# A change to a kernel

A Trainium2 kernel in raw Bass. Each change is traced through the code before it is run; then its result is given, and at the end why.

## The inputs

From the reference program:

~~~python
kernel_name = 'mk_gnn_resnorm_d4_gnn_r16_5ad15f'
~~~

The reference program's inputs, by name, type and shape:

~~~text
x: float32 [3125, 128]
src: int32 [103125]
dst: int32 [103125]
edge_weight: float32 [103125]
L0_gnn_Wq: float32 [128, 128]
L0_gnn_bq: float32 [128]
L0_gnn_Wk: float32 [128, 128]
L0_gnn_bk: float32 [128]
L0_gnn_Wv: float32 [128, 128]
L0_gnn_bv: float32 [128]
L0_gnn_Wo: float32 [128, 128]
L0_gnn_bo: float32 [128]
L0_gnn_ln1_g: float32 [128]
L0_gnn_ln1_b: float32 [128]
L0_gnn_W1: float32 [128, 512]
L0_gnn_b1: float32 [512]
L0_gnn_W2: float32 [512, 128]
L0_gnn_b2: float32 [128]
L0_gnn_ln2_g: float32 [128]
L0_gnn_ln2_b: float32 [128]
L1_gnn_W_self: float32 [2, 128, 128]
L1_gnn_b_self: float32 [2, 128]
L1_gnn_W_neigh: float32 [2, 128, 128]
L1_gnn_b_neigh: float32 [2, 128]
L1_gnn_layer_bias: float32 [2, 128]
L1_gnn_W_agg: float32 [128, 128]
L1_gnn_b_agg: float32 [128]
L2_gnn_W1l: float32 [128, 128]
L2_gnn_b1l: float32 [128]
L2_gnn_W1r: float32 [128, 128]
L2_gnn_b1r: float32 [128]
L2_gnn_a1: float32 [4, 32]
L2_gnn_c1: float32 [128]
L2_gnn_g1: float32 [128]
L2_gnn_be1: float32 [128]
L2_gnn_W2l: float32 [128, 128]
L2_gnn_b2l: float32 [128]
L2_gnn_W2r: float32 [128, 128]
L2_gnn_b2r: float32 [128]
L2_gnn_a2: float32 [4, 32]
L2_gnn_c2: float32 [128]
L2_gnn_g2: float32 [128]
L2_gnn_be2: float32 [128]
L2_gnn_W3l: float32 [128, 128]
L2_gnn_b3l: float32 [128]
L2_gnn_W3r: float32 [128, 128]
L2_gnn_b3r: float32 [128]
L2_gnn_a3: float32 [1, 128]
L2_gnn_c3: float32 [128]
L2_gnn_g3: float32 [128]
L2_gnn_be3: float32 [128]
L3_gnn_W: float32 [128, 128]
L3_gnn_b: float32 [128]
L3_gnn_gamma: float32 [128]
L3_gnn_beta: float32 [128]
~~~

## The kernel

This version passes the check below. Parts that the changes do not touch are left out, as marked.

~~~python
from contextlib import ExitStack
import concourse.bass as bass
import concourse.mybir as mybir
F32 = mybir.dt.float32
I32 = mybir.dt.int32
ALU = mybir.AluOpType
ACT = mybir.ActivationFunctionType
BF16 = mybir.dt.bfloat16
X_AXIS = mybir.AxisListType.X
P = 128
N_NODES = 3125
N_EDGES = 103125
D = 128
BLOCKS = -(-N_NODES // P)
GROUP = 4
WIDE = GROUP * D
# ... lines 17 to 33 left out
STEP_COLS = -(-STEPS // P)
# ... lines 35 to 81 left out
LOCALS = 8
# ... lines 83 to 89 left out
        self.sem, self.base = sem, 0
    def at(self, n):
        return n + self.base
    def advance(self, n):
        self.base += n
# ... lines 95 to 115 left out
        self.eng, self.count, self.n = eng, count, 0
# ... lines 117 to 182 left out
        (name, e, after, emit), g = self.ordered["tensor"][at]
# ... lines 184 to 188 left out
        for at in self.of_group[self.groups[-1]]:
# ... lines 190 to 200 left out
def grp(t, g, width=WIDE):
# ... lines 202 to 207 left out
def row_of_nodes(row):
    return row[:, :].rearrange("p (o d) -> p o d", o=1).to_broadcast([P, GROUP, D])
# ... lines 210 to 213 left out
def transpose_steps(B, name, src, dst, after):
    def turn(eng, g):
        for k in range(GROUP):
            c = g * WIDE + k * D
# ... lines 218 to 222 left out
def matmul_step(name, B, parts, after):
    def mm(eng, g):
        for k in range(GROUP):
            c = g * WIDE + k * D
# ... lines 227 to 231 left out
def add_row_step(name, dst, src, row, op, after):
    def f(eng, g):
        r = row[:, :].rearrange("p (o d) -> p o d", o=1).to_broadcast([P, GROUP, D])
        return eng.tensor_tensor(over_groups(grp(dst, g)), over_groups(grp(src, g)), r, op)
    return (name, "vector", after, f)
def add_step(name, dst, a, b, after, op=ALU.add):
    return (name, "vector", after, lambda eng, g: eng.tensor_tensor(grp(dst, g), grp(a, g), grp(b, g), op))
def scale_heads_step(name, dst, src, factor, heads, after):
    n = GROUP * heads
    def f(eng, g):
        s = grp(factor, g, n).rearrange("p (m o) -> p m o", o=1).to_broadcast([P, n, D // heads])
# ... lines 243 to 248 left out
def layernorm_steps(B, name, dst, src, after, gamma=None, beta=None):
    st, mv, rs = B.ln_stats, B.ln_mean_var, B.ln_rstd
    def stats(eng, g):
        for k in range(GROUP):
            ins = eng.bn_stats(st[:, bass.ds((g * GROUP + k) * 6, 6)], src[:, bass.ds(g * WIDE + k * D, D)])
# ... lines 254 to 260 left out
        return eng.activation(grp(rs, g, GROUP), var, ACT.Sqrt, bias=B.eps[:, 0:1])
    def inverse(eng, g):
        return eng.reciprocal(grp(rs, g, GROUP), grp(rs, g, GROUP))
    def block_of(g, k):
        return (bass.ds(g * WIDE + k * D, D), mv[:, bass.ds((g * GROUP + k) * 2, 1)],
# ... lines 266 to 316 left out
        self.B, self.tab, self.dst_f, self.step_f, self.ones = B, tab, dst_f, step_f, ones
# ... lines 318 to 325 left out
        self.before, self.after = B.sb(ctx, "before", [P, P]), B.sb(ctx, "after", [P, P])
# ... lines 327 to 352 left out
def sort_edges_if_needed(B, order):
    nc = B.nc
    tab, keys, counters, placed = order.tab, order.keys, order.counters, order.placed
    flag, before, after, edge_p, zero = order.flag, order.before, order.after, order.edge_p, order.zero
    token, wait_holder = B.count("sort_token").sem, B.count("sort_wait_holder").sem
    moved_in = [B.count(f"sort_moved{j}").sem for j in range(5)]
    with ExitStack() as ctx:
        row_i = B.sb(ctx, "row_i", [P, P], I32)
        row, same, part = (B.sb(ctx, n, [P, P]) for n in ("row", "same", "part"))
# ... lines 362 to 380 left out
        count_steps = [
            dma_step(lambda c: (row_i[:, :], chunk_of("dst", c).to_broadcast([P, P]))),
# ... lines 383 to 388 left out
            ("vector", 1, lambda e, c: e.tensor_scalar(same[:, :], row[:, :], key[:, 0:1], None, ALU.is_equal)),
            tt(part, same, before, ALU.mult), total_of(rank, part),
            tt(part, same, after, ALU.mult), total_of(later, part), total_of(total, same),
# ... lines 392 to 453 left out
class FirstQueries:
    def __init__(self, B, parts_ctx, ctx):
        w = {n: B.ins["L0_gnn_" + n] for n in ("Wq", "Wk", "Wv", "bq", "bk", "bv")}
        self.table = B.dram("kv", [NODES_PAD, 2 * D])
        self.q = q = B.sb(parts_ctx, "q", [P, GROUPS * WIDE], side="right")
        k_, v_, xt = (B.sb(ctx, n, [P, GROUPS * WIDE], side="right") for n in ("k", "v", "xt"))
# ... lines 460 to 462 left out
        before = "xt"
# ... lines 464 to 472 left out
def lay_out_edges(B, queries):
# ... lines 474 to 479 left out
    B.keys = B.dram("keys", [L + 2, 1])
    keys = B.keys.tensor
    flat = {"src": ins["src"], "dst": ins["dst"], "w": ins["edge_weight"]}
    with ExitStack() as ctx:
# ... lines 484 to 501 left out
        local = B.sb(ctx, "local", [P, STEP_COLS, P])
# ... lines 503 to 538 left out
        with nc.Block() as block:
# ... lines 540 to 572 left out
            def _(eng):
# ... lines 574 to 591 left out
                link(eng.tensor_tensor(
                    entered[:, :, :],
                    first_step[:, :].rearrange("p (o b) -> p o b", o=1).to_broadcast([P, STEP_COLS, BLOCKS - 1]),
                    step_f[:, :].rearrange("p (s o) -> p s o", o=1).to_broadcast([P, STEP_COLS, BLOCKS - 1]),
# ... lines 596 to 637 left out
        B.tab = tab
        with nc.Block() as block:
# ... lines 640 to 653 left out
            def _(eng):
                link = Chain(eng, ve)
                eng.tensor_copy(src_f[:, :, :], rows["src"][:, :, :])
                eng.tensor_copy(B.part[:, 0:1], step_f[:, 0:1])
                eng.tensor_scalar(B.part[:, 1:2], step_f[:, 0:1], -1.0, None, ALU.mult)
                eng.memset(B.part[:, 2:3], 1.0)
                base = base_f[:, :].rearrange("p (c o) -> p c o", o=1).to_broadcast([P, STEP_COLS, P])
                link(eng.tensor_tensor(local[:, :, :], rows["dst"][:, :, :], base, ALU.subtract))
                link(eng.tensor_scalar(local_b[:, :, :], local[:, :, :], -1.0, float(P), ALU.max, ALU.min))
                link(eng.tensor_scalar(local[:, :, :], local[:, :, :], -0.5, P - 0.5, ALU.max, ALU.min))
                link(eng.tensor_tensor(key[:, :, :], local[:, :, :], base, ALU.add))
# ... lines 665 to 668 left out
            def _(eng):
                eng.wait_ge(ve.sem, ve.at(3))
                for j, t in enumerate((src_f, local)):
# ... lines 672 to 686 left out
def one_hot(B, eng, dst, step):
    loc = B.edge_local[:, bass.ds(step, GROUP)].rearrange("p (k o) -> p k o", o=1).to_broadcast([P, GROUP, P])
    io = B.iota[:, :].rearrange("p (o n) -> p o n", o=1).to_broadcast([P, GROUP, P])
    return eng.tensor_tensor(dst, io, loc, ALU.is_equal)
# ... lines 691 to 695 left out
        self.B, self.eng = B, eng
# ... lines 697 to 702 left out
        return self.eng.snap(self.regs[at], min_val=0, max_val=(1 << 30) - 1)
# ... lines 704 to 717 left out
        self.lo, self.at, self.w = (B.sb(ctx, n, [P, A_PAD]) for n in ("adj_lo", "adj_at", "adj_w"))
# ... lines 719 to 723 left out
def lay_out_adjacency(B, A, free):
# ... lines 725 to 730 left out
    with ExitStack() as ctx:
# ... lines 732 to 748 left out
        at, lo, dst = (B.sb(ctx, n, [P, A_COLS, P]) for n in ("a_at", "a_lo", "a_dst"))
# ... lines 750 to 825 left out
        with nc.Block() as block:
# ... lines 827 to 836 left out
            def _(eng):
# ... lines 838 to 895 left out
                link(eng.tensor_tensor(dst[:, :, :], rows["dst"][:, :, :], window[:, :].rearrange(
                    "p (c o) -> p c o", o=1).to_broadcast([P, A_COLS, P]), ALU.subtract))
# ... lines 898 to 929 left out
def dot_scores_and_adjacency(B, A, table, heads, queries, logits, loads):
# ... lines 931 to 933 left out
    with ExitStack() as ctx:
        rows = B.sb(ctx, "rows", [P, RING_STEPS * width])
        local = B.sb(ctx, "local_ring", [P, LOCALS, WIDE], BF16)
        off = B.sb(ctx, "off", [P, 2, WIDE], BF16)
        hot_t = B.sb(ctx, "hot_t", [P, 2, WIDE])
        z = B.sb(ctx, "z", [P, 2, WIDE])
        lo = B.sb(ctx, "lo_hot", [P, A_HOTS, A_GROUP, P])
        at = B.sb(ctx, "at_hot", [P, A_HOTS, A_GROUP, SPAN])
# ... lines 942 to 944 left out
        local_in = [B.count(f"local{h}") for h in range(LOCALS // FETCHED)]
        index, off_made, hot_made, asked, zed = (B.count(n) for n in ("index", "off", "hot", "asked", "zed"))
# ... lines 947 to 954 left out
        with nc.Block() as block:
# ... lines 956 to 983 left out
            def _(eng):
# ... lines 985 to 987 left out
                def make_hot_t(n, slot, ring, landed_at):
                    eng.wait_ge(asked.sem, asked.at(1) + n)
                    eng.wait_ge(local_in[ring // FETCHED].sem, landed_at)
                    eng.activation(off[:, slot, :], local[:, ring, :], ACT.Square, bias=B.part[:, 1:2]).then_inc(off_made.sem, 1)
                    eng.wait_ge(off_made.sem, off_made.at(1) + n)
                    eng.activation(hot_t[:, slot, :], off[:, slot, :], ACT.Relu, bias=B.part[:, 2:3], scale=-1.0
                                   ).then_inc(hot_made.sem, 1)
                def fetch(n, slot):
                    eng.dma_start(local[:, slot:slot + FETCHED, :].rearrange("p k w -> p (k w)"),
                                  bass.AP(tensor=B.local_rows.tensor, offset=n * WIDE, ap=[[0, P], [1, FETCHED * WIDE]])
# ... lines 998 to 1040 left out
            def _(eng):
                eng.sem_inc(zed.sem, RING_GROUPS * 2)
                def make_adjacency_hots(n, slot):
                    eng.wait_ge(summed.sem, summed.at(A_PAIRS) + n * A_PAIRS)
                    for k in range(0, A_GROUP, 2):
                        ins = eng.tensor_tensor(at[:, slot, k:k + 2, :],
                                                A.iota[:, :].rearrange("p (o n) -> p o n", o=1).to_broadcast([P, 2, SPAN]),
                                                steps_of(A.at, n, k).to_broadcast([P, 2, SPAN]), ALU.is_equal)
                    ins.then_inc(hots.sem, 1)
                    for k in range(A_GROUP):
                        c = bass.ds(n * A_GROUP + k, 1)
                        ins = eng.tensor_scalar(lo[:, slot, k, :], B.iota[:, :], A.lo[:, c], A.w[:, c], ALU.is_equal, ALU.mult)
# ... lines 1053 to 1069 left out
            def _(eng):
# ... lines 1071 to 1077 left out
                with eng.Fori(0, RING_TURNS) as i:
                    for q in range(RING_GROUPS):
# ... lines 1080 to 1085 left out
                        eng.wait_ge(hot_made.sem, hot_made.at(1) + n)
                        eng.wait_ge(zed.sem, zed.at((RING_GROUPS - 1) * 2) + n * 2)
                        for k in range(GROUP):
                            at_block = blocks.block(fours[q % 2], k) * D
                            ins = eng.matmul(B.ps[:, (q % 2) * 512 + k * D:(q % 2) * 512 + (k + 1) * D],
                                             hot_t[:, q % 2, k * P:(k + 1) * P], queries[:, bass.ds(at_block, D)],
# ... lines 1092 to 1118 left out
        hot_made.advance(STEP_GROUPS + 1)
# ... lines 1120 to 1128 left out
def node_row_steps(B, name, dst, scratch, ones, per_node, after):
    def spread(eng, g):
        for k in range(GROUP):
            ins = eng.activation(scratch[:, g * WIDE + k * P:g * WIDE + (k + 1) * P], B.ident[:, :], ACT.Copy,
# ... lines 1133 to 1145 left out
    def __init__(self, B, ctx, side="left", groups=range(GROUPS)):
        self.B, self.groups = B, list(groups)
# ... lines 1148 to 1162 left out
def adjacency_pass(B, x, pieces, beside=None, then=None):
    nc = B.nc
    loaded, used = pieces.loaded, pieces.used
    with nc.Block() as block:
# ... lines 1167 to 1174 left out
        def _(eng):
            eng.matmul(B.bank(GROUPS - 1), B.zeros[:, 0:P], B.zeros[:, :], start=True, stop=True, skip_group_check=True)
            for n, (g, c) in enumerate(pieces.order):
                eng.wait_ge(loaded[n % RING].sem, loaded[n % RING].at(16 * (n // RING + 1)))
                for h in range(HI_PIECE):
                    b = c * HI_PIECE + h
                    ins = eng.matmul(B.ps[:, g * WIDE:g * WIDE + pieces.width(g) * P], x[:, b * D:(b + 1) * D],
# ... lines 1182 to 1201 left out
class BesideFirstPass:
# ... lines 1203 to 1208 left out
        self.B, self.turned, self.biases, self.loads = B, turned, biases, loads
# ... lines 1210 to 1219 left out
        self.both = B.sb(ctx, "both", [PORTIONS, PORTION])
# ... lines 1221 to 1228 left out
        B = self.B
# ... lines 1230 to 1243 left out
        B, ve, dma, stored = self.B, self.ve, self.dma, self.stored
# ... lines 1245 to 1267 left out
    def vector(self, eng):
        B, ve, dma, pe = self.B, self.ve, self.dma, self.pe
        kr, masks, flag, rows, both = self.kr, self.masks, self.flag, self.rows, self.both
# ... lines 1271 to 1279 left out
        eng.tensor_scalar(self.upper, B.iota[:, :], B.part[:, 0:1], None, ALU.is_ge)
# ... lines 1281 to 1283 left out
        head = kr[:, :, 1:2].to_broadcast([P, STEP_COLS, P])
        tail = kr[:, :, P:P + 1].to_broadcast([P, STEP_COLS, P])
        eng.tensor_tensor(flag[:, 0, :], kr[:, :, 0], kr[:, :, 1], ALU.is_equal)
        link(eng.tensor_tensor(flag[:, 1, :], kr[:, :, 1], kr[:, :, P], ALU.is_equal))
# ... lines 1288 to 1291 left out
        eng.tensor_tensor(masks[:, :, SAME_AT + 1:SAME_AT + P], kr[:, :, 2:P + 1], kr[:, :, 1:P], ALU.is_equal)
        link(eng.tensor_tensor(masks[:, :, FIRST01_AT:FIRST01_AT + P], here, head, ALU.is_equal))
# ... lines 1294 to 1305 left out
        link(eng.tensor_scalar(B.first_hot[:, 0, :], self.bank(2 * P, PORTIONS), B.part[:, 0:1], None, ALU.is_equal))
        link(eng.tensor_scalar(B.first_hot[:, 1, :], B.first_hot[:, 0, :], -1.0, 1.0, ALU.mult, ALU.add))
        eng.wait_ge(dma.sem, dma.at(16 * (STEP_COLS + 1)))
        go, through = self.flag_row[:, 0, :], self.flag_row[:, 1, :]
        each_head = both[:, :].rearrange("p (o s) -> p o s", o=1).to_broadcast([PORTIONS, MOST_HEADS, PORTION])
# ... lines 1311 to 1340 left out
def gat_pass(B, table, heads, att, xt, xl, own, w_r, b_r, make_end):
# ... lines 1342 to 1344 left out
    SUM_BANKS, ASK_BANK, TURN_BANK = 4, 4, 6
    HOTS, MIXES = 4, 4
# ... lines 1347 to 1349 left out
    with ExitStack() as ctx:
        rows = B.sb(ctx, "rows", [P, RING_PORTIONS, PORTION_GROUPS, GROUP * LINE])
        index = B.sb(ctx, "index", [P, RING_PORTIONS, PORTION], I32)
        local = B.sb(ctx, "local_ring", [P, LOCALS, WIDE], BF16)
        hot_t = B.sb(ctx, "hot_t", [P, HOTS, WIDE])
        z = B.sb(ctx, "z", [P, 2, WIDE])
        lg = B.sb(ctx, "logits", [P, RING_PORTIONS, P])
        hot = B.sb(ctx, "vhot", [P, MIXES, WIDE])
        mix = B.sb(ctx, "mix", [P, MIXES, WIDE])
        mask = B.sb(ctx, "mask", [P, RING_PORTIONS, MASK_WIDE])
        row_mask = B.sb(ctx, "row_mask", [1, RING_PORTIONS, ROW_WIDE])
        queries = B.sb(ctx, "xr", [P, GROUPS * WIDE])
# ... lines 1362 to 1373 left out
        local_in = [B.count(f"local{h}") for h in range(LOCALS // FETCHED)]
        masks_in = [B.count(f"masks{h}") for h in range(RING_PORTIONS)]
        asked_index, hot_made, asked, zed, reduced = (
            B.count("gat_" + n) for n in ("index", "hot", "asked", "zed", "reduced"))
        soft, turned, kept, stored = (B.count("gat_" + n) for n in ("soft", "turned", "kept", "stored"))
        hot_v, mixed, used, moved, blank = (B.count("gat_" + n) for n in ("hot_v", "mixed", "used", "moved", "blank"))
        wait_holder = B.count("wait_holder")
        picked = [B.count(f"gat_picked{half}") for half in range(2)]
        end = make_end(z[:, :, :].rearrange("p s w -> p (s w)"), hot)
        targets, of_nodes = (B.count("gat_" + n) for n in ("targets", "of_nodes"))
        NODE_OPS = 5
        def node_op(g, k):
            return g * NODE_OPS + k
        def run_portions(eng, emit):
            with eng.Fori(0, 1):
                emit(0, 0, 0, True, False)
            with eng.Fori(0, 1):
                emit(1, 1, 0, True, True)
            with eng.Fori(0, PORTIONS // RING_PORTIONS) as i:
                emit(i * RING_PORTIONS + 2, 2, i, True, True)
                emit(i * RING_PORTIONS + 3, 0, i + 1, True, True)
                emit(i * RING_PORTIONS + 4, 1, i + 1, True, True)
            emit(PORTIONS, 2, PORTIONS // RING_PORTIONS, False, True)
            emit(PORTIONS + 1, 0, PORTIONS // RING_PORTIONS + 1, False, False)
        def summed(p, q, ahead):
# ... lines 1399 to 1404 stand in the diff
            return ((four // (1 << (shift + 2)) + banks) % SUM_BANKS).with_bounds(min_val=0, max_val=SUM_BANKS - 1) * 512
        def in_portion(t, q):
            return t.rearrange("p (h s) -> p s h", h=heads)[:, q * GROUP:(q + 1) * GROUP, :]
        def by_head(row):
            return row.rearrange("p (h s) -> p h s", h=heads)
        def mask_of(slot, at, n):
            return mask[0:R, slot, at:at + n]
        def row_of(slot, at, n):
            return row_mask[:, slot, at:at + n].rearrange("p (o s) -> p o s", o=1).to_broadcast([1, heads, n])
        def scan_row(slot, at):
            return row_mask[:, slot, at:at + heads * OPEN]
        def flat(t):
            return t[:, :, :].rearrange("p h s -> p (h s)")
        with nc.Block() as block:
            @block.gpsimd
            def _(eng):
                def portion(p, slot, turn, scored, weighed):
                    if not scored:
                        return
                    eng.wait_ge(asked_index.sem, asked_index.at(1) + p)
                    for q in range(PORTION_GROUPS):
                        eng.wait_ge(mixed.sem, mixed.at(1 + q) + p * PORTION_GROUPS)
                        eng.sem_inc(wait_holder.sem, 1)
# ... lines 1428 to 1438 left out
            def _(eng):
                eng.sem_inc(stored.sem, 16 * RING_PORTIONS)
                def fetch(n, ring):
                    if not (isinstance(n, int) and n < LOCALS):
                        eng.wait_ge(hot_made.sem, hot_made.at(FETCHED - LOCALS) + n)
                    eng.dma_start(local[:, ring:ring + FETCHED, :].rearrange("p k w -> p (k w)"),
                                  bass.AP(tensor=B.local_rows.tensor, offset=n * WIDE, ap=[[0, P], [1, FETCHED * WIDE]])
# ... lines 1446 to 1474 left out
            def _(eng):
                def ask(p, slot):
                    eng.activation(index[:, slot, :], B.edge_src[:, bass.ds(p * PORTION, PORTION)], ACT.Copy).then_inc(asked_index.sem, 1)
                def make_hot(v, m):
# ... lines 1479 to 1484 left out
                    eng.activation(hot[:, v % MIXES, :], hot[:, v % MIXES, :], ACT.Relu, bias=B.part[:, 2:3], scale=-4.0).then_inc(hot_v.sem, 1)
# ... lines 1486 to 1525 left out
                eng.wait_ge(blank.sem, blank.at(1))
                moved_blocks = [BlockRegisters(B, eng, PORTION_GROUPS) for h in range(RING_PORTIONS)]
                run_portions(eng, portion)
                last = (GROUPS - 1) % SUM_BANKS * 512
                eng.activation(B.sums[:, GROUPS * WIDE:(GROUPS + 1) * WIDE], B.ps[:, last:last + WIDE], ACT.Copy).then_inc(moved.sem, 1)
                for regs in moved_blocks:
                    regs.free()
                end.scalar(eng)
            @block.vector
            def _(eng):
                first_block = [eng.alloc_register(f"first{B.fresh()}") for h in range(RING_PORTIONS)]
                eng.memset(kept_max[:, :, :, :, :], 0.0)
                if R < P:
                    eng.memset(lg[:, :, :], 0.0)
                    eng.memset(carry_row[:, :, :], 0.0)
                    for t in (top, ex, total, run, scans):
                        eng.memset(t[:, :], 0.0)
                eng.memset(ones[:, :], 1.0)
                eng.memset(row_b[:, :, PORTION:OPEN], -BIG)
                eng.memset(row_f[:, :, 0:1], -BIG)
                eng.memset(sum_before[:, :], 0.0).then_inc(blank.sem, 1)
                eng.wait_ge(blank.sem, blank.at(1))
                eng.sem_inc(soft.sem, OPS)
                eng.sem_inc(zed.sem, 1)
# ... lines 1550 to 1556 stand in the diff
                    def link(ins):
                        soft_n[0] += 1
                        ins.then_inc(soft.sem, 1)
                        eng.wait_ge(soft.sem, soft.at(soft_n[0]) + p * OPS)
                    def turned_at(k):
                        eng.wait_ge(turned.sem, turned.at(k - TURNED) + p * TURNED)
                    def kept_at(k):
                        eng.wait_ge(kept.sem, kept.at(k - KEPT) + p * KEPT)
                    def scan_maxima():
                        kept_at(1)
                        eng.wait_ge(masks_in[other].sem, masks_in[other].at(16 * (heads + 1))
                                    + (turn if slot else turn - 1) * (16 * (heads + 1)))
                        reset = mask_of(other, RESET_AT, P + 1)
                        link(eng.tensor_tensor_scan(scans[0:R, 0:P], reset[:, 0:P], lt[0:R, :], -BIG, ALU.add, ALU.max))
                        link(eng.tensor_tensor_scan(backwards(scans[0:R, P:2 * P]), backwards(reset[:, 1:P + 1]),
                                                    backwards(scans[0:R, 0:P]), -BIG, ALU.add, ALU.max))
                    def take_ends():
                        turned_at(2)
                        bank = turned_in(1)
                        link(eng.tensor_copy(row_f[:, :, 1:OPEN], by_head(bank[0:1, 0:R])))
                        link(eng.tensor_copy(row_b[:, :, 0:PORTION], by_head(bank[0:1, P:P + R])))
                    def carry_maxima():
                        link(eng.tensor_tensor_scan(flat(open_f), scan_row(other, FWD_AT), flat(row_f), -BIG, ALU.add, ALU.max))
# ... lines 1580 to 1605 left out
                    def rescale():
# ... lines 1607 to 1616 left out
                        link(eng.tensor_tensor(sums, sums, scale[:, :].rearrange("p (h o) -> p h o", o=1).to_broadcast([P, heads, dim]),
                                               ALU.mult))
                    def add_totals():
                        link(eng.scalar_tensor_tensor(out=total[0:R, :], in0=mask_of(other, FIRST01_AT, P), scalar=carry[0:R, 2:3],
                                                      in1=run[0:R, :], op0=ALU.mult, op1=ALU.add))
                        assert soft_n[0] == OPS
                    def weigh(v, m, of):
                        eng.wait_ge(used.sem, used.at(1) + m)
                        weights = in_portion(alpha[:, :], v).rearrange("p s (h o) -> p s h o", o=1)
                        for k in range(0, GROUP, GROUP // 2):
                            half = slice(k, k + GROUP // 2)
                            ins = eng.tensor_tensor(over_groups(mix[:, v % MIXES, :])[:, half, :].rearrange("p k (h d) -> p k h d", h=heads),
                                                    lined(rows[:, of, v, :])[:, half, 0:D].rearrange("p k (h d) -> p k h d", h=heads),
                                                    weights[:, half, :, :].to_broadcast([P, GROUP // 2, heads, dim]), ALU.mult)
                        ins.then_inc(mixed.sem, 1)
                    early = {1: take_ends, 2: take_carry, 4: rescale}
                    late = (scan_maxima, carry_maxima, maxima, carry_sums, add_totals)
                    for q in range(PORTION_GROUPS):
                        n = p * PORTION_GROUPS + q
                        zz = z[:, q % 2, :]
                        if scored:
                            here = landed[slot * PORTION_GROUPS + q]
                            eng.wait_ge(asked.sem, asked.at(3) + n)
# ... lines 1640 to 1646 stand in the diff
                            ins.then_inc(reduced.sem, 1)
                        if weighed and q in early:
                            early[q]()
                        if scored:
                            eng.wait_ge(reduced.sem, reduced.at(2 * q + 1) + p * SCORED)
                            eng.tensor_reduce(in_portion(lg[:, slot, 0:R], q), zz.rearrange("p (k h d) -> p k h d", k=GROUP, h=heads),
                                              X_AXIS, ALU.add).then_inc(reduced.sem, 1)
                        if scored and q == PORTION_GROUPS - 1:
                            eng.wait_ge(reduced.sem, reduced.at(2 * PORTION_GROUPS) + p * SCORED)
                            all_logits = lg[:, slot, 0:R].rearrange("p (h q k) -> p q k h", h=heads, k=GROUP)
                            linear = rows[:, slot, :, :].rearrange("p q (k c) -> p q k c", c=LINE)[:, :, :, D:D + heads]
                            eng.tensor_tensor(all_logits, all_logits, linear, ALU.add).then_inc(reduced.sem, 1)
                        if weighed and q < len(late):
                            late[q]()
                        if summed(p, q, 1):
                            back = 1 if q + 1 >= BEHIND - PORTION_GROUPS else 2
                            weigh((q + 1 - BEHIND) % PORTION_GROUPS, p * PORTION_GROUPS + (q + 1 - BEHIND), (slot - back) % RING_PORTIONS)
                        if weighed and q == 2:
                            scan_sums()
                        if scored:
                            at = (q + 3) % LOCALS
                            eng.wait_ge(asked.sem, asked.at(2) + n)
                            make_hot_t(n + 3, at, local_in[at // FETCHED].at(16 * ((q + 3) // LOCALS + 1)) + p * 16)
                def node_targets():
                    done = [0]
                    def link(ins):
                        done[0] += 1
                        ins.then_inc(of_nodes.sem, 1)
                        eng.wait_ge(of_nodes.sem, of_nodes.at(done[0]))
                    row = b_r[:, :].rearrange("p (o d) -> p o d", o=1).to_broadcast([P, GROUP, D])
                    a = att[:, :].rearrange("p (o d) -> p o d", o=1).to_broadcast([P, GROUP, D])
                    for g in range(GROUPS):
                        x, zz = grp(queries, g), z[:, g % 2, :]
                        eng.wait_ge(targets.sem, targets.at(g + 1))
                        link(eng.tensor_tensor(over_groups(x), over_groups(B.bank(ASK_BANK + g % 4)), row, ALU.add))
                        link(eng.tensor_tensor(over_groups(zz), over_groups(x), row_part(xl, g), ALU.add))
                        link(eng.scalar_tensor_tensor(out=over_groups(zz), in0=over_groups(zz), scalar=0.0, in1=a, op0=ALU.max, op1=ALU.mult))
                        mine = grp(own, g, GROUP * heads)
                        link(eng.tensor_reduce(mine, zz.rearrange("p (m d) -> p m d", d=dim), X_AXIS, ALU.add))
                        mine = mine.rearrange("p (k h) -> p k h", h=heads)
# ... lines 1687 to 1692 stand in the diff
                for r in first_block:
                    eng.free_register(r)
                eng.wait_ge(moved.sem, moved.at(STEP_GROUPS + 3))
                end.vector(eng)
            @block.tensor
            def _(eng):
                eng.sem_inc(asked.sem, 2)
                eng.sem_inc(used.sem, MIXES)
                eng.sem_inc(moved.sem, 2)
                for g in range(GROUPS):
                    if g >= 4:
                        eng.wait_ge(of_nodes.sem, of_nodes.at(node_op(g - 4, 1)))
                    for k in range(GROUP):
                        c = g * WIDE + k * D
                        ins = eng.matmul(B.bank(ASK_BANK + g % 4)[:, k * D:(k + 1) * D], xt[:, c:c + D], w_r[:, :], start=True, stop=True)
                    ins.then_inc(targets.sem, 1)
                for b in range(SUM_BANKS):
                    eng.matmul(B.bank(b), B.zeros[:, 0:P], B.zeros[:, :], start=True, stop=True, skip_group_check=True)
                blocks = BlockRegisters(B, eng, RING_PORTIONS * PORTION_GROUPS)
                def ask(n, slot, four):
                    at = (ASK_BANK + slot % 2) * 512
                    eng.wait_ge(hot_made.sem, hot_made.at(1) + n)
                    for k in range(GROUP):
                        at_block = blocks.block(four, k) * D
                        ins = eng.matmul(B.ps[:, at + k * D:at + (k + 1) * D], hot_t[:, slot, k * P:(k + 1) * P],
                                         queries[:, bass.ds(at_block, D)], start=True, stop=True)
                    ins.then_inc(asked.sem, 1)
                def portion(p, slot, turn, scored, weighed):
# ... lines 1721 to 1724 left out
                    def turn_logits():
                        at = (TURN_BANK + 0 % 2) * 512
                        eng.wait_ge(reduced.sem, reduced.at(0) + p * SCORED)
                        eng.transpose(B.ps[:, at:at + P], lg[:, (slot - 1) % RING_PORTIONS, :], B.ident[:, :]).then_inc(turned.sem, 1)
                    def turn_ends():
                        at = (TURN_BANK + 1 % 2) * 512
# ... lines 1731 to 1733 left out
                    def turn_carry():
                        at = (TURN_BANK + 2 % 2) * 512
# ... lines 1736 to 1738 left out
                    def turn_weights():
                        at = (TURN_BANK + 3 % 2) * 512
# ... lines 1741 to 1743 left out
                    def turn_sums():
                        at = (TURN_BANK + 4 % 2) * 512
# ... lines 1746 to 1749 left out
                    def turn_totals():
                        at = (TURN_BANK + 5 % 2) * 512
# ... lines 1752 to 1776 left out
                    for q in range(PORTION_GROUPS):
# ... lines 1778 to 1784 left out
                        if scored:
                            eng.wait_ge(zed.sem, zed.at(1) + n)
                            ask(n + 1, (q + 1) % HOTS, next_of[q])
# ... lines 1788 to 1792 left out
                eng.wait_ge(blank.sem, blank.at(1))
                with eng.Fori(0, 1):
                    ask(0, 0, blocks.load(0, 1, 0)[0])
                run_portions(eng, portion)
                blocks.free()
                end.tensor(eng)
        for t in range(RING_PORTIONS):
            turns = len(range(t, PORTIONS, RING_PORTIONS))
            masks_in[t].advance(16 * (heads + 1) * turns)
            for q in range(PORTION_GROUPS):
                landed[t * PORTION_GROUPS + q].advance(16 * GROUP * turns)
        for h, c in enumerate(local_in):
            c.advance(16 * len(range(h * FETCHED, ASKED_FOR, LOCALS)))
        asked_index.advance(PORTIONS + 2)
        hot_made.advance(ASKED_FOR)
        asked.advance(STEP_GROUPS + 3)
        zed.advance(STEP_GROUPS + 1)
        reduced.advance(SCORED * PORTIONS)
        soft.advance(OPS * (PORTIONS + 1))
        turned.advance(TURNED * PORTIONS)
        kept.advance(KEPT * PORTIONS)
        stored.advance(16 * (RING_PORTIONS + PORTIONS))
        hot_v.advance(2 * STEP_GROUPS)
# ... lines 1816 to 1822 stand in the diff
class LastWeights:
    LINKS = 11
    def __init__(self, B, ctx, heads, own):
        self.B, self.heads, self.own = B, heads, own
        self.we, self.ws, self.top, self.tot, self.new = (
            B.sb(ctx, n, [P, BLOCKS_PAD * heads]) for n in ("we", "ws", "top", "tot", "new"))
        self.none = B.sb(ctx, "none", [P, BLOCKS_PAD])
        self.picked = [B.count(f"gat_picked{half}") for half in range(2)]
        self.small, self.exps = B.count("gat_small"), B.count("gat_exps")
    def sync(self, eng):
        pass
    def tensor(self, eng):
        pass
    def scalar(self, eng):
        eng.wait_ge(self.small.sem, self.small.at(6))
        eng.activation(self.we[:, :], self.we[:, :], ACT.Exp)
        eng.activation(self.ws[:, :], self.ws[:, :], ACT.Exp).then_inc(self.exps.sem, 1)
    def vector(self, eng):
        B, heads, own = self.B, self.heads, self.own
        we, ws, top, tot, new, none = self.we, self.ws, self.top, self.tot, self.new, self.none
        link = Chain(eng, self.small)
        def by_node(t):
            return t[:, :].rearrange("p (b h) -> p b h", h=heads)
        eng.tensor_scalar(none[:, :], B.degree[:, :], 0.5, -BIG, ALU.is_lt, ALU.mult)
        for half, (lo, hi) in enumerate(((0, HALVES[0][1] * GROUP), (HALVES[1][0] * GROUP, BLOCKS))):
            eng.wait_ge(self.picked[half].sem, self.picked[half].at(16 * (hi - lo)))
            has = B.has_edges[:, lo:hi].rearrange("p (b o) -> p b o", o=1).to_broadcast([P, hi - lo, heads])
            eng.tensor_tensor(B.extra_sums[:, lo:hi, 0:heads], B.got[:, lo:hi, 0, 0:heads], has, ALU.mult)
            link(eng.tensor_tensor(B.extra_sums[:, lo:hi, heads:2 * heads], B.got[:, lo:hi, 1, 0:heads], has, ALU.mult))
        link(eng.tensor_tensor(by_node(top), extras(B, heads, 2 * heads),
                               none[:, :].rearrange("p (b o) -> p b o", o=1).to_broadcast([P, BLOCKS_PAD, heads]), ALU.add))
# ... lines 1854 to 1868 left out
class NextTable:
    SMALL = 9
    def __init__(self, B, scratch, products, wt, following, heads, own, next_heads, xl, h, table):
        self.B, self.wt, self.following, self.heads, self.own, self.xl, self.h, self.table = B, wt, following, heads, own, xl, h, table
# ... lines 1873 to 1895 left out
        B, wt, h, heads, place = self.B, self.wt, self.h, self.heads, self.place
# ... lines 1897 to 1916 left out
        eng.activation(grp(self.h, g), self.B.bank(g), ACT.Relu, scale=self.wt["g_col"][:, 0:1], bias=self.wt["be_col"][:, 0:1]
                       ).then_inc(self.kept.sem, 1)
    def vector(self, eng):
        B, wt, following, heads, own, xl, h = self.B, self.wt, self.following, self.heads, self.own, self.xl, self.h
# ... lines 1921 to 1937 left out
        def smalls(half, lo, hi):
# ... lines 1939 to 1941 left out
            has = B.has_edges[:, lo:last].rearrange("p (b o) -> p b o", o=1).to_broadcast([P, last - lo, heads])
# ... lines 1943 to 1945 left out
            link(eng.tensor_tensor(by_block(top, lo, hi), B.extra_sums[:, lo:hi, heads:2 * heads],
                                   none[:, lo:hi].rearrange("p (b o) -> p b o", o=1).to_broadcast([P, hi - lo, heads]), ALU.add))
# ... lines 1948 to 1954 left out
            link(eng.tensor_tensor(w[:, :, at], w[:, :, at], tot[:, at].rearrange("p (o n) -> p o n", o=1).to_broadcast(
                [P, 2, (hi - lo) * heads]), ALU.mult))
            assert n[0] == SMALL * (half + 1)
        def weigh(dst, j, g):
            m = GROUP * heads
            f = grp(w[:, j, :], g, m).rearrange("p (m o) -> p m o", o=1).to_broadcast([P, m, dim])
            rows = grp(dst, g).rearrange("p (m d) -> p m d", m=m)
            return eng.tensor_tensor(rows, rows, f, ALU.mult)
        def add_row(g, src, row):
            r = row[:, :].rearrange("p (o d) -> p o d", o=1).to_broadcast([P, GROUP, D])
            return over_groups(src), r
        def sums(a, b):
            for g in range(a, b):
                did(weigh(h, 0, g), ("e", g))
            for g in range(a, b):
                lines = row_part(xl, g).rearrange("p k (h d) -> p k h d", h=heads)
                own_weight = grp(w[:, 1, :], g, GROUP * heads).rearrange("p (k h o) -> p k h o", k=GROUP, o=1)
                did(eng.tensor_tensor(lines, lines, own_weight.to_broadcast([P, GROUP, heads, dim]), ALU.mult), ("s", g))
# ... lines 1973 to 1979 left out
            for g in range(a, b):
                wait_for("c", g)
                for k in range(GROUP):
                    ins = eng.bn_stats(B.ln_stats[:, bass.ds((g * GROUP + k) * 6, 6)], h[:, bass.ds(g * WIDE + k * D, D)])
# ... lines 1984 to 2023 left out
    def tensor(self, eng):
        B, h = self.B, self.h
        def turn(g):
            eng.wait_ge(self.normed.sem, self.normed.at(g + 1))
            for k in range(GROUP):
                c = g * WIDE + k * D
                ins = eng.transpose(B.ps[:, c:c + D], h[:, c:c + D], B.ident[:, :])
            ins.then_inc(self.turned.sem, 1)
        def make(g):
            eng.wait_ge(self.kept.sem, self.kept.at(g + 1))
            for k in range(GROUP):
                c = g * WIDE + k * D
# ... lines 2036 to 2202 left out
def value_pass(B, heads, extra, extra_width):
    nc = B.nc
    dim = D // heads
    with ExitStack() as ctx:
        vals = B.sb(ctx, "vals", [P, BODY_GROUPS, WIDE])
        hot = B.sb(ctx, "vhot", [P, BODY_GROUPS, GROUP, P])
        hot_b = B.sb(ctx, "vhot_b", [P, BODY_GROUPS, GROUP, P], BF16)
        mix = B.sb(ctx, "mix", [P, BODY_GROUPS, WIDE])
# ... lines 2211 to 2213 left out
        mixed, used, hot_made, halved, split = (B.count(n) for n in ("mixed", "used", "vhot", "halved", "split"))
        blank = B.count("blank")
# ... lines 2216 to 2218 left out
        def part(q, j):
            return parts[:, q, :, j * EXTRA:j * EXTRA + extra_width]
        with nc.Block() as block:
# ... lines 2222 to 2229 left out
            def _(eng):
                eng.wait_ge(blank.sem, blank.at(1))
                with eng.Fori(0, TURNS) as i:
                    for q in range(BODY_GROUPS):
                        n = i * BODY_GROUPS + q
                        eng.wait_ge(used.sem, used.at(1) + n)
                        eng.activation(part(q, 0), extras_of(n), ACT.Copy).then_inc(halved.sem, 1)
                        eng.wait_ge(hot_made.sem, hot_made.at(1) + n)
                        eng.activation(hot_b[:, q, :, :], hot[:, q, :, :], ACT.Copy).then_inc(halved.sem, 1)
                        eng.wait_ge(split.sem, split.at(1) + n * 2)
                        eng.activation(part(q, 1), rest[:, q, :, 0:extra_width], ACT.Copy).then_inc(halved.sem, 1)
            @block.gpsimd
            def _(eng):
                with eng.Fori(0, TURNS) as i:
                    for q in range(BODY_GROUPS):
                        n = i * BODY_GROUPS + q
                        eng.wait_ge(halved.sem, halved.at(1) + n * 3)
                        eng.tensor_tensor(rest[:, q, :, 0:extra_width], extras_of(n), part(q, 0), ALU.subtract
                                          ).then_inc(split.sem, 1)
                        eng.wait_ge(halved.sem, halved.at(3) + n * 3)
                        eng.tensor_tensor(part(q, 2), rest[:, q, :, 0:extra_width], part(q, 1), ALU.subtract
                                          ).then_inc(split.sem, 1)
            @block.vector
            def _(eng):
                eng.memset(B.extra_sums[:, :, :], 1.0)
                eng.memset(parts[:, :, :, :], 0.0).then_inc(blank.sem, 1)
                eng.sem_inc(mixed.sem, BODY_GROUPS)
                with eng.Fori(0, TURNS) as i:
                    for q in range(BODY_GROUPS):
                        n = i * BODY_GROUPS + q
                        eng.wait_ge(used.sem, used.at(1) + n)
                        one_hot(B, eng, hot[:, q, :, :], n * GROUP).then_inc(hot_made.sem, 1)
                        eng.wait_ge(loaded[q].sem, loaded[q].at(16) + i * 16)
                        f = extra[:, bass.ds(n * (GROUP * EXTRA), GROUP * EXTRA)].rearrange(
                            "p (k c) -> p k c", c=EXTRA)[:, :, 0:heads].rearrange(
                            "p k (h o) -> p k h o", o=1).to_broadcast([P, GROUP, heads, dim])
# ... lines 2266 to 2292 left out
        hot_made.advance(STEP_GROUPS)
        halved.advance(3 * STEP_GROUPS)
        split.advance(2 * STEP_GROUPS)
        blank.advance(1)
# ... lines 2297 to 2300 left out
    sums = B.extra_sums[:, 0:BLOCKS, :]
# ... lines 2302 to 2320 left out
def attention_layer(B, queries, parts_ctx, allocate):
# ... lines 2322 to 2324 left out
    with ExitStack() as ctx:
# ... lines 2326 to 2358 left out
        def hidden_mm(c):
            return lambda eng, g: eng.matmul(B.bank(g), w1[:, c * D:(c + 1) * D],
                                             tr[:, g * WIDE:(g + 1) * WIDE], start=True, stop=True)
# ... lines 2362 to 2371 left out
        before = "ht"
# ... lines 2373 to 2396 left out
        orders = {"tensor": [(OUT, 0), (OUT, 1), (TURNED, 0), (INNER, 0), (TURNED, 1), (INNER, 1), (SECOND, 0), (SECOND, 1)],
                  "scalar": [(OUT, 0), (OUT, 1), (FIRST, 0), (TURNED, 0), (FIRST, 1), (INNER, 0), (TURNED, 1), (INNER, 1),
                             (SECOND, 0), (SECOND, 1)]}
        node_sweeps(B, out, first, turned, inner, second, orders=orders, beside=fetch)
# ... lines 2401 to 2445 left out
class GatTiles:
    def __init__(self, B, ctx):
        self.xl = B.sb(ctx, "xl", [P, BLOCKS_PAD * LINE])
        self.sums = B.sb(ctx, "moved_sums", [P, max((GROUPS + 1) * WIDE, STEP_COLS * MASK_WIDE)])
        B.sums = self.sums[:, 0:(GROUPS + 1) * WIDE]
        self.h = self.sums[:, WIDE:(GROUPS + 1) * WIDE]
# ... lines 2452 to 2465 left out
def gatv2_layers(B, gat, table, last):
    xl, h, weights = gat.xl, gat.h, gat.weights
    for layer, heads in ((1, 4), (2, 4), (3, 1)):
        wt = weights[layer]
        with ExitStack() as lctx:
# ... lines 2471 to 2491 left out
            steps += [scale_heads_step("e", h, h, we, heads, []),
                      ("s", "vector", [], lambda eng, g: eng.tensor_tensor(
                          row_part(xl, g), row_part(xl, g),
                          grp(ws, g, GROUP).rearrange("p (k o) -> p k o", o=1).to_broadcast([P, GROUP, D]), ALU.mult)),
# ... lines 2496 to 2506 left out
class LastLayer:
    def __init__(self, B, ctx):
        self.B, self.ctx = B, ctx
    def allocate(self):
        B, ctx = self.B, self.ctx
        self.a, self.tr, self.root_row = (B.sb(ctx, n, [P, GROUPS * WIDE], side="right") for n in ("na", "ntr", "root_row"))
# ... lines 2513 to 2540 left out
    adjacency_pass(B, last.a, last.pieces, then=GroupSteps(B, steps + gelu + end, last.pieces))
def build(nc, ins, out):
    with ExitStack() as ctx:
        B = Builder(nc, ctx, ins, out)
        B.ps = ctx.enter_context(nc.psum_tensor("sums", [P, 8 * 512], F32))
        B.x = B.sb(ctx, "x", [P, GROUPS * WIDE])
        B.ident = B.sb(ctx, "ident", [P, P])
        B.zeros = B.sb(ctx, "zeros", [P, 512], mybir.dt.bfloat16)
        B.iota = B.sb(ctx, "iota", [P, P])
        B.eps = B.sb(ctx, "eps", [P, 1])
        B.part = B.sb(ctx, "part", [P, 3])
        B.edge_src, B.edge_local = (B.sb(ctx, n, [P, STEPS_PAD]) for n in ("edge_src", "edge_local"))
        B.first_hot = B.sb(ctx, "first_hot", [P, 2, PORTIONS])
        B.node_at = B.sb(ctx, "node_at", [P, BLOCKS], I32)
        B.has_edges = B.sb(ctx, "has_edges", [P, BLOCKS])
        B.got = B.sb(ctx, "got", [P, BLOCKS, 2, 4])
        B.index_ring = B.sb(ctx, "index_ring", [P, RING_STEPS], I32)
        B.blocks = B.sb(ctx, "blocks", [1, STEPS_PAD], mybir.dt.uint8)
        B.ln_stats = B.sb(ctx, "ln_stats", [P, BLOCKS_PAD * 6])
        B.ln_mean_var = B.sb(ctx, "ln_mean_var", [P, BLOCKS_PAD * 2])
        B.ln_rstd = B.sb(ctx, "ln_rstd", [P, BLOCKS_PAD])
        B.degree, B.degree_1, B.inv_degree, B.root_degree = (
            B.sb(ctx, n, [P, BLOCKS_PAD]) for n in ("degree", "degree_1", "inv_degree", "root_degree"))
        B.extra_sums = B.sb(ctx, "extra_sums", [P, BLOCKS_PAD, EXTRA])
        B.spool = B.dram("spool", [STEP_GROUPS * P, WIDE])
        B.local_rows = B.dram("local_rows", [STEPS_PAD * P], BF16)
        B.adj = B.dram("adj", [BLOCKS * P, A_WIDE])
        B.masks = B.dram("masks", [STEPS, MASK_WIDE])
        B.row_masks = B.dram("row_masks", [PORTIONS, ROW_WIDE])
        B.maxima = B.dram("maxima", [P * STEPS, 8])
# ... lines 2571 to 2575 left out
        with ExitStack() as gat_ctx:
            with ExitStack() as node_ctx:
                tiles, gcn = [], []
                def allocate():
                    tiles.extend(B.sb(node_ctx, f"node{j}", [P, GROUPS * WIDE], side="right") for j in range(6))
# ... lines 2581 to 2602 left out
~~~

## The check

Each version is built for the chip and then run in the instruction-level simulator with its race detector on. The run must end, and the outputs must be finite and agree with the reference within bounds. A version can fail by a data race, a semaphore race, a deadlock, NaN or inf, wrong values, a read of memory that it has not written, or a refusal by the build. The simulator fills memory that was never written with NaN and refuses most reads of bytes that still belong to an earlier tile.

## Change 1, to the kernel above

~~~diff
--- before.py
+++ after.py
@@ -1399,6 +1399,8 @@
             if not isinstance(p, int):
                 return True
             return 0 <= p * PORTION_GROUPS + q + ahead - BEHIND < STEP_GROUPS
+        att_in_bank = B.ps[:, TURN_BANK * 512 + 2 * P:TURN_BANK * 512 + 3 * P]
+        lane_in_bank = B.ps[:, TURN_BANK * 512 + 3 * P:TURN_BANK * 512 + 3 * P + 1]
         def turned_in(k):
             return B.bank(TURN_BANK + k % 2)
         def bank_after(four, shift, banks):
@@ -1550,7 +1552,7 @@
                 eng.sem_inc(mixed.sem, RING_PORTIONS * PORTION_GROUPS)
                 def make_hot_t(n, at, landed_at):
                     eng.wait_ge(local_in[at // FETCHED].sem, landed_at)
-                    eng.tensor_scalar(hot_t[:, at % HOTS, :], local[:, at, :], B.part[:, 0:1], None, ALU.is_equal).then_inc(hot_made.sem, 1)
+                    eng.tensor_tensor(hot_t[:, at % HOTS, :], local[:, at, :], lane_in_bank.to_broadcast([P, WIDE]), ALU.is_equal).then_inc(hot_made.sem, 1)
                 def portion(p, slot, turn, scored, weighed):
                     other = (slot - 1) % RING_PORTIONS
                     soft_n = [0]
@@ -1640,7 +1642,7 @@
                             eng.wait_ge(here.sem, here.at(16 * GROUP) + turn * (16 * GROUP))
                             eng.tensor_tensor(over_groups(zz), over_groups(B.bank(ASK_BANK + q % 2)), lined(rows[:, slot, q, :])[:, :, 0:D], ALU.add).then_inc(zed.sem, 1)
                             eng.wait_ge(zed.sem, zed.at(2) + n)
-                            a = att[:, :].rearrange("p (o d) -> p o d", o=1).to_broadcast([P, GROUP // 2, D])
+                            a = att_in_bank.rearrange("p (o d) -> p o d", o=1).to_broadcast([P, GROUP // 2, D])
                             for k in range(0, GROUP, GROUP // 2):
                                 half = over_groups(zz)[:, k:k + GROUP // 2, :]
                                 ins = eng.scalar_tensor_tensor(out=half, in0=half, scalar=0.0, in1=a, op0=ALU.max, op1=ALU.mult)
@@ -1687,6 +1689,9 @@
                         link(eng.tensor_tensor(mine, mine, linear_part(xl, g, heads), ALU.add))
                     assert done[0] == NODE_OPS * GROUPS
                 node_targets()
+                eng.tensor_copy(lane_in_bank, B.part[:, 0:1])
+                eng.tensor_copy(att_in_bank, att[:, :]).then_inc(blank.sem, 1)
+                eng.wait_ge(blank.sem, blank.at(2))
                 for n in range(3):
                     make_hot_t(n, n, local_in[0].at(16))
                 run_portions(eng, portion)
@@ -1816,7 +1821,7 @@
         mixed.advance(STEP_GROUPS + RING_PORTIONS * PORTION_GROUPS)
         used.advance(STEP_GROUPS + MIXES)
         moved.advance(STEP_GROUPS + 3)
-        blank.advance(1)
+        blank.advance(2)
         end.done()
         targets.advance(GROUPS)
         of_nodes.advance(NODE_OPS * GROUPS)
~~~

### Trace

1. The diff, in order.
 - Two names: `att_in_bank` = `B.ps` columns 3328 to 3455 and `lane_in_bank` = column 3456, since `TURN_BANK` is 6. In bank 6 (columns 3072 to 3583) these are offsets 256 to 383 and 384.
 - `make_hot_t`: `tensor_scalar` with `B.part[:, 0:1]` becomes `tensor_tensor` with a broadcast `lane_in_bank`.
 - The scored block: `a` comes from `att_in_bank`.
 - After `node_targets()`: two copies into bank 6, an increment of `blank` and a wait for 2.
 - `blank.advance(1)` becomes `advance(2)`.

2. Are the operands legal? `make_hot_t` reads `local` (SBUF, bf16) and one PSUM tensor, broadcast from [P, 1] to [P, 512]. `scalar_tensor_tensor` takes `half` from SBUF and `a` from PSUM as [P, 2, 128]. The Trainium skill's PSUM page allows one PSUM tensor input per VectorE instruction, and its 4-byte write rule is met by the fp32 copies. `att[:, :]` is [P, 128] and the target is 3P - 2P = 128 columns. Legal.

3. Are the bytes written before the first read? Both copies are VectorE; the second carries `then_inc(blank.sem, 1)`. The initial memset took `blank` to 1, so `blank.at(2)` is met by the copy. The lane copy carries no increment of its own, but it precedes the att copy on a queue that the skill calls strict FIFO, and the wait follows both. The first `make_hot_t(0, 0, ...)` comes after. The waits of ScalarE and TensorE for `blank.at(1)` still hold at 2, and `advance(2)` matches two increments. Closed.

4. Can the node phase still own bank 6 at the copies? 3125 nodes give 25 blocks and 7 groups. `ASK_BANK + g % 4` uses bank 6 for g = 2 and g = 6. VectorE waits `targets.at(7)` and links its read of g = 6 before leaving `node_targets`. TensorE then clears banks 0 to 3 and asks into banks 4 and 5. Portion 0 has `weighed` False, so no logits of an earlier portion are turned. The copies are ordered after the last node write.

5. Do later transposes overwrite offsets 256 to 384? `turn_logits` writes `B.ps[:, at:at + P]`, offsets 0 to 127 of bank 6. `turn_carry` and `turn_sums` also start in bank 6, but their widths are left out. `first` flags clear bits over a bank, not data, so the narrow transpose leaves att and lane intact. No overwrite follows from the printed lines.

6. Are the reads of bank 6 ordered against those transposes? In portion 0's last group q = PORTION_GROUPS - 1, VectorE issues `all_logits ... .then_inc(reduced.sem, 1)`, then possibly `weigh`, then waits `asked.at(2) + n` and runs `make_hot_t(n + 3, ...)`, reading `lane_in_bank`. TensorE's `turn_logits` for p = 1 waits only `reduced.at(0) + p * SCORED`, which that all_logits increment meets, then transposes into bank 6. The ask for n already precedes, so the `asked` wait is met. Nothing in these waits orders the read of bank 6 with the transpose.

7. Portion 1, q = 0: VectorE adds into `zz`, waits its own `zed`, and runs two `scalar_tensor_tensor` instructions reading `att_in_bank`. Its first wait on the turn chain is `kept_at(1)` in `scan_maxima`, a `late` entry at q = 0, after those reads. The transpose behind that `kept` must therefore be able to run before it. Could `zed` order it? It is incremented by the add, before the att reads. `reduced` at p * SCORED belongs to portion 0. Neither covers the reads.

8. A middle trip repeats this: in every weighed and scored portion, groups read bank 6 for att and lane, while `turn_logits`, `turn_carry` and `turn_sums` write it. In the tail, portion PORTIONS is not scored, so these new reads stop there; the conflict has been met long before.

9. Does a different column excuse it? The PSUM page states that a TensorE write and a VectorE read in one bank and quadrant collide even at disjoint columns, and must be guarded by bank and quadrant. Both operands cover all 128 partitions, so all four quadrants are shared. Before the change, att and lane came from SBUF, and the printed bank 6 read of VectorE's turn chain waited on `turned`.

10. Weighing: shapes, initialisation and semaphore counts hold. The printed waits leave VectorE reads of bank 6 unordered with TensorE transposes from portion 1 on. The likely result is a PSUM bank conflict; a pass would need the detector to consider only overlapping bytes.

Verdict before the run: it fails with a data race (chance of passing: 20 in 100).

### Result

The version failed with a data race.

~~~text
PsumBankConflict: PSUM bank conflict (core 0): PE WRITE(sums) and the earlier DVE READ(sums) both use PSUM bank 6, partitions 0-31, and nothing orders them: the earlier instruction is DVE instruction #3656 and engine PE is only synchronized with DVE instructions through #3655.
Prior Instruction I-11982 : DVE TensorTensor wait:S[s_local0]>=464 out=[dt.float32@hot_t_281_set+1024:[[2048, 128], [1, 512]]] in=[dt.bfloat16@local_ring_280_set+1024:[[4096, 128], [1, 512]], dt.float32@sums_set+3456:[[4096, 128], [0, 512]]] op=AluOpType.is_equal  update:S[s_gat_hot]++1
Current Instruction I-13940 :  PE Matmult wait:S[s_gat_reduced]>=17 out=[dt.float32@sums_set+3072:[[4096, 128], [1, 128]]] in=[dt.float32@ident_2_set:[[128, 128], [1, 128]], dt.float32@logits_283_set:[[384, 128], [1, 128]]] start_tensor_calc=True stop_tensor_calc=True is_transpose=True tile_size=(128, 128) tile_position=(0, 0)  update:S[s_gat_turned]++1
~~~

## Trying a fix

Step 6 found it: #3656, `make_hot_t` reading `sums` column 3456, is unordered with PE's transpose at 3072 behind `s_gat_reduced` >= 17; step 7 adds `att_in_bank`. The constants need their own bank: asks keep bank 4, bank 5 becomes free, and each ask waits for the preceding add.

~~~diff
--- before.py
+++ after.py
@@ -1400,6 +1400,6 @@
                 return True
             return 0 <= p * PORTION_GROUPS + q + ahead - BEHIND < STEP_GROUPS
-        att_in_bank = B.ps[:, TURN_BANK * 512 + 2 * P:TURN_BANK * 512 + 3 * P]
-        lane_in_bank = B.ps[:, TURN_BANK * 512 + 3 * P:TURN_BANK * 512 + 3 * P + 1]
+        att_in_bank = B.ps[:, (ASK_BANK + 1) * 512 + 2 * P:(ASK_BANK + 1) * 512 + 3 * P]
+        lane_in_bank = B.ps[:, (ASK_BANK + 1) * 512 + 3 * P:(ASK_BANK + 1) * 512 + 3 * P + 1]
         def turned_in(k):
             return B.bank(TURN_BANK + k % 2)
@@ -1641,5 +1641,5 @@
                             eng.wait_ge(asked.sem, asked.at(3) + n)
                             eng.wait_ge(here.sem, here.at(16 * GROUP) + turn * (16 * GROUP))
-                            eng.tensor_tensor(over_groups(zz), over_groups(B.bank(ASK_BANK + q % 2)), lined(rows[:, slot, q, :])[:, :, 0:D], ALU.add).then_inc(zed.sem, 1)
+                            eng.tensor_tensor(over_groups(zz), over_groups(B.bank(ASK_BANK)), lined(rows[:, slot, q, :])[:, :, 0:D], ALU.add).then_inc(zed.sem, 1)
                             eng.wait_ge(zed.sem, zed.at(2) + n)
                             a = att_in_bank.rearrange("p (o d) -> p o d", o=1).to_broadcast([P, GROUP // 2, D])
@@ -1716,5 +1716,5 @@
                 blocks = BlockRegisters(B, eng, RING_PORTIONS * PORTION_GROUPS)
                 def ask(n, slot, four):
-                    at = (ASK_BANK + slot % 2) * 512
+                    at = ASK_BANK * 512
                     eng.wait_ge(hot_made.sem, hot_made.at(1) + n)
                     for k in range(GROUP):
@@ -1789,5 +1789,5 @@
                             turns[q]()
                         if scored:
-                            eng.wait_ge(zed.sem, zed.at(1) + n)
+                            eng.wait_ge(zed.sem, zed.at(2) + n)
                             ask(n + 1, (q + 1) % HOTS, next_of[q])
                         load_blocks(q + 1)
~~~

After `node_targets` no printed TensorE write reaches bank 5 until the end phase, whose printed writes follow VectorE's work. The wait `zed.at(2) + n` counts add n, so ask n + 1 cannot overwrite unread sums in bank 4, and its largest target equals the total of `zed`. The risk is a deadlock: TensorE now waits one add longer, and the placement of its transposes is left out. A pass is likely. Chance of passing: 84 in 100.

The patched version passed the check.

The pass bears out the bank cause; it was not run on a chip. Moving both constants to bank 5 cures the fault and keeps their PSUM reads. The single ask bank and the later `zed` wait, tested only together, give up the overlap of ask n + 1 with add n. The try's "need their own bank" is too strict: the rule forbids only unordered accesses to one bank and quadrant. The feared deadlock did not occur.

## Why change 1 failed

The PSUM page of the Trainium skill supplies the deciding rule: a TensorE write and a VectorE read of one bank and quadrant collide even at disjoint columns. Before the change the lane number and `att` came from SBUF, so these instructions needed no order against the transposes.

On a chip, overlap would raise `PSUM_COLLISION` and can corrupt the read, by the PSUM page; not run.

The trace in hindsight. Step 6 decided it.

Step 9 is false in "the printed bank 6 read of VectorE's turn chain waited on `turned`": the printed read is in `take_ends`, which uses `turned_in(1)`, bank 6 + 1 = 7. Any bank 6 read of that chain stands in lines left out.

Step 8 rests on left-out lines for `turn_carry` and `turn_sums`, whose waits are not printed. The `att_in_bank` race of step 7 is likely but not in the message; the patched version moves that read to bank 5 as well, so no run tested it alone.

The result settles step 10's doubt: the checker objects by bank, since the columns of the write and of the read do not overlap.

To carry over. When an operand moves from SBUF into spare columns of a PSUM bank, check each read against every other engine's access to that bank and quadrant. Either the other engine waits for a semaphore incremented once the read is done, or the read waits for one incremented once the other access is done.
